# A change to a kernel

A Trainium2 kernel in raw Bass. Each change is traced through the code before it is run; then its result is given, and at the end why.

## The inputs

From the reference program:

~~~python
kernel_name = 'mk_conv_seq_d4_conv_nhwc768_r2_fec910'
~~~

The reference program's inputs, by name, type and shape:

~~~text
x: float32 [2, 64, 64, 384]
L0_conv_w1: float32 [2, 8, 48, 48]
L0_conv_b1: float32 [2, 8, 48]
L0_conv_w2: float32 [2, 8, 48, 48]
L0_conv_b2: float32 [2, 8, 48]
L1_conv_w1: float32 [2, 8, 48, 48]
L1_conv_b1: float32 [2, 8, 48]
L1_conv_w2: float32 [2, 8, 48, 48]
L1_conv_b2: float32 [2, 8, 48]
L2_conv_w1: float32 [8, 48, 48, 2]
L2_conv_b1: float32 [8, 48, 2]
L2_conv_w2: float32 [8, 48, 48, 2]
L2_conv_b2: float32 [8, 48, 2]
L3_conv_w1: float32 [2, 8, 48, 48]
L3_conv_b1: float32 [2, 8, 48]
L3_conv_w2: float32 [2, 8, 48, 48]
L3_conv_b2: float32 [2, 8, 48]
~~~

## The kernel

This version passes the check below. Parts that the changes do not touch are left out, as marked.

~~~python
import numpy as np
B, H, W, C = 2, 64, 64, 384
NB = 8
BS = C // NB
P = 128
NT = C // P
HP = H // 2
KW = W // 2 + 1
Q = 64
TOK = H * W
BANK = 512
BANKS = 8
ONE = BS
HALF = 64
MROWS = HALF + BS
LAMBDA = 0.01
S1_GROUP = 3
S1_UNITS = -(-HP // S1_GROUP)
T_GROUP = BANK // P
T1_UNITS = -(-KW // T_GROUP)
M_GROUP = BANK // H
M_SIZES = [M_GROUP, M_GROUP, 6, 6, 5]
STEPS = NB // 2 * len(M_SIZES)
TB = BS // NT
INV_UNITS = Q * H // BANK
S5_ORDER = [*range(1, INV_UNITS), 0]
TILE_PARTS = 4
PAIRS = -(-KW // 2)
EVEN = C // 2 + 1
MIDDLE = P // 2 + 1
PREP_OPERANDS, PREP_STEPS = 6, 10
VECTOR_DIFFS = 2
TAIL = 3 * INV_UNITS
def group(n, size, total):
    return n * size, min(size, total - n * size)
def forward_order():
    s1 = [[("S1", t, g) for g in range(S1_UNITS)] for t in range(NT)]
    t1 = [[("T1", t, g) for g in range(T1_UNITS)] for t in range(NT)]
    return s1[0] + s1[1] + t1[0] + s1[2] + t1[1] + t1[2]
def inverse_order():
    s5, t2, s6 = ([[(s, t, u) for u in units] for t in range(NT)]
                  for s, units in (("S5", S5_ORDER), ("T2", range(INV_UNITS)), ("S6", range(INV_UNITS))))
    return s5[0] + s5[1] + t2[0] + t2[1] + s6[0] + s5[2] + s6[1] + t2[2] + s6[2]
def step_of(n):
    g = n // (NB // 2)
    return n % (NB // 2), sum(M_SIZES[:g]), M_SIZES[g]
def s2_units(n):
    return -(-step_of(n)[2] // T_GROUP)
def s2_group(n, u):
    return group(u, -(-step_of(n)[2] // s2_units(n)), step_of(n)[2])
def conv_order():
    mid = []
    for n in range(STEPS + 2):
        if n < STEPS:
            mid += [("S2", n, u) for u in range(s2_units(n))]
        for lag, s in ((1, "S3"), (2, "S4")):
            if 0 <= n - lag < STEPS:
                mid += [(s, n - lag, 0), (s, n - lag, 1)]
    return forward_order() + mid + inverse_order()
def hartley_order():
    def cols(m):
        return range(group(m, 2, KW)[1])
    mid = [("F2", 0, k) for k in cols(0)] + [("CF", 0)]
    for m in range(PAIRS):
        mid += [("TJ", m, 0), ("TJ", m, 1)]
        if m + 1 < PAIRS:
            mid += [("F2", m + 1, k) for k in cols(m + 1)]
        mid += [("H1", m, 0), ("H1", m, 1)]
        if m + 1 < PAIRS:
            mid += [("CF", m + 1)]
        mid += [("H2", m)]
        if m > 0:
            mid += [("CI", m - 1, "even"), ("CI", m - 1, "odd")]
    mid += [("CI", PAIRS - 1, "even"), ("CI", PAIRS - 1, "odd")]
    return forward_order() + mid + inverse_order()
class Counts:
    VECTOR = {"S4", "T2", "S6", "CF", "H2", ("CI", "odd")}
    SCALAR = {"S1", "S2", "S3", "F2", "TJ", "H1", ("CI", "even"), "S5 of tile 2"}
    def __init__(self, order):
        self.order = order
        self.unit, self.by, self.emptied = {}, {}, {}
        self.bank, self.before, holds = {}, {}, {}
        skip = -len(order) % BANKS
        jump = order.index(("T1", 0, 0))
        for n, key in enumerate(order):
            b = (n if n < jump else n + skip) % BANKS
            self.bank[key], self.before[key] = b, holds.get(b)
            holds[b] = key
        self.vec = self.act = 0
        for n, key in enumerate(order):
            self.unit[key] = n
            kinds = {key[0], (key[0], key[-1]), f"{key[0]} of tile {key[1]}"}
            self.by[key] = ("vec" if kinds & self.VECTOR else "act" if kinds & self.SCALAR
                            else ("vec", "act")[key[2] % 2])
            if self.by[key] == "vec":
                self.vec += 1
                self.emptied[key] = self.vec
            else:
                self.act += 1
                self.emptied[key] = self.act
        self.fills = len(order)
def slots():
    return np.array([NT * m + t for t in range(NT) for m in range(TB)])
def constants():
    def cos(a, n):
        return np.cos(2 * np.pi * (a % n) / n).round(17) + 0.0
    def sin(a, n):
        a = a % n
        s = np.sin(2 * np.pi * a / n)
        return np.where((2 * a) % n == 0, 0.0, s)
# ... lines 111 to 142 left out
    odd = np.zeros(C, bool)
# ... lines 144 to 148 left out
    inv_c = np.zeros((2, HALF, NB // 2, C))
# ... lines 150 to 155 left out
def build(nc, x, consts, fwd_c_dram, inv_c_dram, conv_w3, conv_w4, conv_bias, l1_w3, l1_w3_bias, l1_q, l1_e, l1_t,
# ... lines 157 to 162 left out
    ALU = mybir.AluOpType
    ACT = mybir.ActivationFunctionType
    conv, dht = Counts(conv_order()), Counts(hartley_order())
    ctx = ExitStack()
    with ctx:
        def sb(name, shape):
            return ctx.enter_context(nc.sbuf_tensor(name, shape, F32))
        def sem(name):
            return ctx.enter_context(nc.semaphore(name))
        def dram(name, shape):
            return nc.dram_tensor(name, shape, F32, kind="Internal").ap()
# ... lines 174 to 176 left out
        l1_first = dram("l1_first", (MROWS, NB * MROWS))
        l1_second = dram("l1_second", (MROWS, NB * HALF))
        X = sb("X", [P, NT, HP, P])
        mid_at = nc.sbuf_base
        mid = sb("mid", [P, NB * HALF * KW])
        D = sb("D", [P, KW, C])
        ring = sb("ring", [P, 2 * P * KW])
        const = sb("const", [P, consts.shape[1]])
        Bpad = mid[:, 0:NB * HALF * KW].rearrange("p (k b s) -> p k b s", b=NB, s=HALF)
        Bpair = mid[:, 0:NB * HALF * KW].rearrange("p (k a n) -> p k a n", a=NB // 2, n=P)
        Bm = mid[:, 0:KW * C].rearrange("p (k c) -> p k c", c=C)
        tables = mid[:, KW * C:KW * C + (NT + NB // 2) * C]
        warm = sb("warm", [P, 2 + NT])
        def cst(name):
            at, n = const_at[name]
            return const[:, at:at + n]
        identity, dft_w, dft_h, dft_h_uv = (cst(n) for n in ("identity", "dft_w", "dft_h", "dft_h_uv"))
        def A(t):
            return ring[:, (t % 2) * P * KW:(t % 2 + 1) * P * KW].rearrange("p (r k) -> p r k", k=KW)
        def E(t):
            at = (t % 2) * P * HP
            return ring[:, at:at + P * HP].rearrange("p (r h) -> p r h", h=HP)
# ... lines 199 to 201 left out
        inv_w_parts = ctx.enter_context(nc.sbuf_tensor("inv_w_parts", [P, 2, 2, P], F32R))
        def G(t, part):
            return g_parts[part][:, (t % 2) * HP * P:(t % 2 + 1) * HP * P]
        def in_ring(sizes):
            at, views = 0, []
            for n in sizes:
                views.append(ring[:, at:at + n])
                at += n
            assert at <= 2 * P * KW
            return views
        W3, W4 = NB * MROWS, NB * 2 * BS
        modes0, modes1, hidden0, hidden1, clip0, clip1, w3, w4, bias = in_ring([2 * BANK] * 4 + [M_GROUP * BS] * 2 + [W3, W4, NB])
        modes, hidden, clip = (modes0, modes1), (hidden0, hidden1), (clip0, clip1)
        assert 4 * 2 * BANK + 2 * M_GROUP * BS >= P * KW
        w3 = w3.rearrange("p (b r) -> p b r", r=MROWS)
        w4 = w4.rearrange("p (b r) -> p b r", r=2 * BS)
        UV, J0, J1, pair0, pair1, hid0, hid1, shrunk0, shrunk1, clip_l1, w3_l1, w4_l1, flipped0, flipped1 = in_ring(
            [NT * P, NB * MROWS, NB * MROWS] + [BANK] * 7 + [NB * MROWS, NB * HALF, C, C])
        assert NT * P + 2 * NB * MROWS + 7 * BANK >= P * KW
        UV = UV.rearrange("p (t n) -> p t n", n=P)
        J = [v.rearrange("p (b r) -> p b r", r=MROWS) for v in (J0, J1)]
        pair, hid, shrunk, flipped = (pair0, pair1), (hid0, hid1), (shrunk0, shrunk1), (flipped0, flipped1)
        w3_l1 = w3_l1.rearrange("p (b r) -> p b r", r=MROWS)
        w4_l1 = w4_l1.rearrange("p (b r) -> p b r", r=HALF)
        fwd_c = tables[:, 0:NT * C].rearrange("p (t c) -> p t c", c=C)
        inv_c = tables[:, NT * C:].rearrange("p (g c) -> p g c", c=C)
        def tile_in_D(t):
            return Dflat[:, t * HP * P:(t + 1) * HP * P]
        def tile_in_X(t):
            return X[:, t].rearrange("p h c -> p (h c)")
        Dflat = D[:, :, :].rearrange("p k c -> p (k c)")
        Xflat = X[:, :, :, :].rearrange("p t h c -> p (t h c)")
        prep, prep_at, at = {}, {}, 0
# ... lines 235 to 240 left out
        def load_prep(eng, first, src, loaded):
            parts, n_rows, n = src.shape
            dst = Xflat[0:n_rows, prep_at[first]:prep_at[first] + parts * n]
            eng.dma_start(dst.rearrange("p (a c) -> p a c", c=n), src.rearrange("a p c -> p a c")).then_inc(loaded, 16)
        bank = [ctx.enter_context(nc.psum_tensor(f"bank{i}", [P, BANK], F32)) for i in range(BANKS)]
        filled = sem("filled")
        vec_emptied = sem("vec_emptied")
        act_emptied = sem("act_emptied")
        high_written = sem("high_written")
        matrix_high = sem("matrix_high")
        matrix_low = sem("matrix_low")
        clipped = sem("clipped")
        consts_loaded = sem("consts_loaded")
        prep_loaded = sem("prep_loaded")
        prep_t_loaded = sem("prep_t_loaded")
        prep_v_loaded = sem("prep_v_loaded")
        prep_v_step = sem("prep_v_step")
        prep_step = sem("prep_step")
# ... lines 259 to 262 left out
        tables_loaded = sem("tables_loaded")
# ... lines 264 to 280 left out
        def wait_stored(eng, t, results, differences):
            if results > 0:
                eng.wait_ge(stored[t], 16 * TILE_PARTS * results)
            if differences > 0:
                eng.wait_ge(difference_stored[t], 16 * differences)
        def part_rows(c):
            return slice(c * HP // TILE_PARTS, (c + 1) * HP // TILE_PARTS)
        def rows(a):
            return a.rearrange("(h p) c -> p h c", p=P)
        class Pass:
            def __init__(self, layer, plan, number, fills, vec, act, copies=None):
                self.t2_units = number * (NT * INV_UNITS)
                self.copies = copies
                self.layer, self.plan = layer, plan
                self.fills, self.vec, self.act = fills, vec + BANKS, act + 1
                self.scale_in = 1.0 if layer in (0, 1) else 0.5 / H
                self.scale_out = [1.0 / TOK, 2.0 / (B * TOK * C), 2.0 / H, 1.0 / H][layer]
                self.inv_h = cst("inv_h_dht" if layer == 1 else "inv_h")
                self.inv_w = inv_w_parts[:, 1 if layer == 1 else 0]
            def bank(self, key):
                return bank[self.plan.bank[key]]
            def fill_of(self, key):
                return self.fills + self.plan.unit[key] + 1
            def wait_filled(self, eng, key):
                eng.wait_ge(filled, self.fill_of(key))
            def wait_emptied(self, eng, *keys):
                for engine, emptied, before in (("vec", vec_emptied, self.vec), ("act", act_emptied, self.act)):
                    counts = [self.plan.emptied[key] for key in keys if self.plan.by[key] == engine]
                    if counts:
                        eng.wait_ge(emptied, before + max(counts))
            def wait_bank(self, pe, key, *others):
                before = self.plan.before[key]
                if before is None:
                    pe.wait_ge(vec_emptied, self.vec - BANKS + self.plan.bank[key] + 1)
                    self.wait_emptied(pe, *others)
                else:
                    self.wait_emptied(pe, *others, before)
            def wait_all(self, eng, stage, t):
                self.wait_emptied(eng, *[key for key in self.plan.order if key[:2] == (stage, t)])
        def pass_l0(i):
            return Pass(0, conv, i, i * conv.fills, i * conv.vec, i * conv.act, i * NT + NT)
        def pass_l1(i):
            return Pass(1, dht, i + 2, i * dht.fills + 2 * conv.fills, i * dht.vec + 2 * conv.vec,
                        i * dht.act + 2 * conv.act, i * NT + (B + 1) * NT)
        def pass_l23(i, layer):
            n = layer - 2
            return Pass(layer, conv, i * 2 + (4 + n), i * (2 * conv.fills) + (2 * conv.fills + 2 * dht.fills + n * conv.fills),
                        i * (2 * conv.vec) + (2 * conv.vec + 2 * dht.vec + n * conv.vec),
                        i * (2 * conv.act) + (2 * conv.act + 2 * dht.act + n * conv.act), i * NT + (2 * B + 1) * NT)
        def mlp_passes_before(i, layer):
            return i if layer == 0 else i * 2 + layer
        CLIPS = 2 * STEPS
        def clips_before(i, layer):
            if layer == 0:
                return i * CLIPS
            if layer == 1:
                return i * PAIRS + 2 * CLIPS
            return i * (2 * CLIPS) + (2 * PAIRS + layer * CLIPS)
        block = ctx.enter_context(nc.Block())
        @block.sync
        def _(sp):
            sp.dma_start(const[:, :], consts).then_inc(consts_loaded, 16)
            def load(src, t):
                dst = tile_in_D(t).rearrange("p (h c) -> p h c", c=P)
                for c, loaded in enumerate(x_loaded[t]):
                    h = part_rows(c) if t == 0 else slice(0, HP)
                    sp.dma_start(dst[:, h], rows(src)[:, h, t * P:(t + 1) * P]).then_inc(loaded, 16)
            def store_difference(n, t):
                sp.wait_ge(differed[t], TILE_PARTS * n)
                sp.dma_start(rows(second_in)[:, :, t * P:(t + 1) * P], X[:, t]).then_inc(difference_stored[t], 16)
            for i in range(B):
                if i > 0:
                    sp.wait_ge(filled, pass_l0(i).fills - TAIL)
                for t in range(NT):
                    load(x[i], t)
            sp.wait_ge(filled, pass_l1(0).fills - TAIL)
            for t in range(NT):
                wait_stored(sp, t, 1, 0)
                load(after_l0[0], t)
            def load_tables(p):
                sp.wait_ge(filled, p.fills)
                sp.dma_start(tables[:, 0:NT * C], fwd_c_dram).then_inc(tables_loaded, 16)
                sp.dma_start(tables[:, NT * C:], inv_c_dram).then_inc(tables_loaded, 16)
            load_tables(pass_l1(0))
            for t in range(NT - 1):
                store_difference(1, t)
            for t in range(NT):
                wait_stored(sp, t, B, 0)
            for i in range(B):
                p = pass_l1(i)
                if i > 0:
                    sp.wait_ge(filled, p.fills - TAIL)
                    for t in range(NT):
                        wait_stored(sp, t, B, 1)
                        load(second_in, t)
                    load_tables(p)
                p.wait_filled(sp, ("T1", 1, T1_UNITS - 1))
                image = after_l0[i].rearrange("(h w) c -> h w c", w=W)
                for m in range(PAIRS):
# ... lines 380 to 418 left out
            def free_tiles(results, differences):
                for t in range(NT):
                    wait_stored(pool, t, results, differences)
                    nc.gpsimd.memset(warm[:, 2 + t:3 + t], 0.0).then_inc(x_free[t], 1)
            def store_part(dst, t, c):
                h = part_rows(c)
                pool.dma_start(rows(dst)[:, h, t * P:(t + 1) * P], X[:, t, h]).then_inc(stored[t], 16)
            def store(p, dst, results, differences):
                for t in range(NT):
                    for c in range(TILE_PARTS):
                        p.wait_emptied(pool, ("S6", t, (c + 1) * INV_UNITS // TILE_PARTS - 1))
                        store_part(dst, t, c)
                free_tiles(results, differences)
# ... lines 432 to 444 left out
            def zero_pads(p):
                if p.fills > 0:
                    pool.wait_ge(filled, p.fills)
                nc.gpsimd.memset(Bpad[:, :, :, BS:], 0.0).then_inc(pads_zeroed, 1)
# ... lines 449 to 484 left out
        def _(pe):
# ... lines 486 to 501 left out
                def t1(t):
                    p.wait_all(pe, "S1", t)
                    for g in range(T1_UNITS):
                        key = ("T1", t, g)
                        p.wait_bank(pe, key)
                        k0, nk = group(g, T_GROUP, KW)
                        for k in range(nk):
                            mm = nc.tensor.transpose(p.bank(key)[:, k * P:(k + 1) * P], A(t)[:, :, k0 + k], identity)
                        mm.then_inc(filled, 1)
# ... lines 511 to 516 left out
            def inverse(p):
                def s5(t):
                    for u in S5_ORDER:
                        key = ("S5", t, u)
                        kws = [0, KW - 1, 1, 2, 3] if u == 0 else range(4 * u, 4 * u + 4)
                        steps = [n for n in range(STEPS) if n % (NB // 2) == NB // 2 - 1
                                 and step_of(n)[1] <= max(kws)]
                        p.wait_bank(pe, key, *([("S4", steps[-1], 1)] if t == 0 and p.layer != 1 else []))
                        at = 0
                        for k in kws:
                            rhs = p.inv_h[:, 2 * H:3 * H] if k in (0, KW - 1) else p.inv_h[:, 0:2 * H]
                            n = rhs.shape[1]
                            mm = nc.tensor.matmul(p.bank(key)[:, at:at + n], D[:, k, t * P:(t + 1) * P], rhs,
                                                  start=True, stop=True)
                            at += n
                        mm.then_inc(filled, 1)
                def t2(t):
                    p.wait_all(pe, "S5", t)
                    for u in range(INV_UNITS):
                        key = ("T2", t, u)
                        p.wait_bank(pe, key)
                        for k in range(T_GROUP):
                            mm = nc.tensor.transpose(p.bank(key)[:, k * P:(k + 1) * P], E(t)[:, :, u * T_GROUP + k],
                                                     identity)
                        mm.then_inc(filled, 1)
                def s6(t):
                    if t == 0:
                        pe.wait_ge(matrix_low, 2)
                    for u in range(INV_UNITS):
                        key = ("S6", t, u)
                        p.wait_bank(pe, key, ("T2", t, u))
                        products = ((0, 0), (1, 0), (0, 1))
                        for n, (matrix, g) in enumerate(products):
                            mm = nc.tensor.matmul(p.bank(key)[:, :], p.inv_w[:, matrix],
                                                  G(t, g)[:, u * BANK:(u + 1) * BANK],
                                                  start=n == 0, stop=n == len(products) - 1)
                        mm.then_inc(filled, 1)
                s5(0)
                s5(1)
                t2(0)
                t2(1)
                s6(0)
                s5(2)
                s6(1)
                t2(2)
                s6(2)
            def mlp(p, i):
                def s2(n):
                    a, k0, nk = step_of(n)
                    for u in range(s2_units(n)):
                        key = ("S2", n, u)
                        at, cols = s2_group(n, u)
                        units = sorted({(k0 + at) // T_GROUP, (k0 + at + cols - 1) // T_GROUP})
                        p.wait_bank(pe, key, *([("T1", NT - 1, g) for g in units] if a == 0 else []))
                        for k in range(cols):
                            mm = nc.tensor.matmul(p.bank(key)[:, k * P:(k + 1) * P], Bpair[:, k0 + at + k, a], dft_h,
                                                  start=True, stop=True)
                        mm.then_inc(filled, 1)
                def s3(n):
                    a, _, nk = step_of(n)
                    p.wait_emptied(pe, ("S2", n, s2_units(n) - 1))
                    for b in range(2):
                        key = ("S3", n, b)
                        p.wait_bank(pe, key)
                        nc.tensor.matmul(p.bank(key)[0:MROWS, 0:nk * H], w3[:, 2 * a + b],
                                         modes[n % 2][:, b * BANK:b * BANK + nk * H],
                                         start=True, stop=True).then_inc(filled, 1)
                def s4(n):
                    a, _, nk = step_of(n)
                    for b in range(2):
                        key = ("S4", n, b)
                        p.wait_bank(pe, key)
                        p.wait_emptied(pe, ("S3", n, b))
                        for k in range(-(-nk // 2)):
                            mm = nc.tensor.matmul(p.bank(key)[:, k * 2 * BS:(k + 1) * 2 * BS],
                                                  hidden[n % 2][0:MROWS, b * BANK + k * P:b * BANK + (k + 1) * P],
                                                  w4[0:MROWS, 2 * a + b], start=True, stop=True)
                        mm.then_inc(filled, 1)
# ... lines 595 to 605 left out
            def hartley(p, i):
                def f2(m):
                    k0, nk = group(m, 2, KW)
                    pe.wait_ge(folded, i * PAIRS + (m + 1))
                    for k in range(nk):
                        key = ("F2", m, k)
                        p.wait_bank(pe, key)
                        for t in range(NT):
                            mm = nc.tensor.matmul(p.bank(key)[:, t * P:(t + 1) * P], Bm[:, k0 + k, t * P:(t + 1) * P],
                                                  dft_h_uv, start=True, stop=True)
                        mm.then_inc(filled, 1)
                def cf(m):
                    key, nk = ("CF", m), group(m, 2, KW)[1]
                    p.wait_bank(pe, key)
                    p.wait_emptied(pe, ("F2", m, nk - 1))
                    for t in range(NT):
                        mm = nc.tensor.matmul(p.bank(key)[0:nk * H, 0:C], UV[:, t, 0:nk * H], fwd_c[:, t],
                                              start=t == 0, stop=t == NT - 1)
                    mm.then_inc(filled, 1)
                def tj(m):
                    p.wait_emptied(pe, ("CF", m))
                    pe.wait_ge(flipped_placed, i * PAIRS + (m + 1))
                    for half in range(2):
                        key = ("TJ", m, half)
                        p.wait_bank(pe, key)
                        for b in range(4):
                            mm = nc.tensor.transpose(p.bank(key)[0:MROWS, b * P:(b + 1) * P], J[m % 2][:, half * 4 + b],
                                                     identity)
                        mm.then_inc(filled, 1)
                def h1(m):
                    nk = group(m, 2, KW)[1]
                    for half in range(2):
                        key = ("H1", m, half)
                        p.wait_bank(pe, key)
                        p.wait_emptied(pe, ("TJ", m, half))
                        for b in range(4):
                            mm = nc.tensor.matmul(p.bank(key)[0:MROWS, b * P:b * P + nk * H],
                                                  w3_l1[0:MROWS, half * 4 + b], pair[half][0:MROWS, b * P:b * P + nk * H],
                                                  start=True, stop=True)
                        mm.then_inc(filled, 1)
                def h2(m):
                    key, nk = ("H2", m), group(m, 2, KW)[1]
                    p.wait_bank(pe, key)
                    p.wait_emptied(pe, ("H1", m, 1))
                    for b in range(NB):
                        row, g = b % 2 * HALF, b // 2
                        mm = nc.tensor.matmul(p.bank(key)[row:row + HALF, g * P:g * P + nk * H], w4_l1[0:MROWS, b],
                                              hid[b // 4][0:MROWS, b % 4 * P:b % 4 * P + nk * H],
                                              start=True, stop=True)
                    mm.then_inc(filled, 1)
                def ci(m):
                    p.wait_emptied(pe, ("H2", m))
                    n = group(m, 2, KW)[1] * H
                    for part, cols in (("even", slice(0, EVEN)), ("odd", slice(EVEN, C))):
                        key = ("CI", m, part)
                        p.wait_bank(pe, key)
                        for g in range(NB // 2):
                            mm = nc.tensor.matmul(p.bank(key)[0:n, 0:cols.stop - cols.start],
                                                  shrunk[m % 2][:, g * P:g * P + n], inv_c[:, g, cols],
                                                  start=g == 0, stop=g == NB // 2 - 1)
                        mm.then_inc(filled, 1)
                f2(0)
                pe.wait_ge(tables_loaded, i * 32 + 32)
                cf(0)
                pe.wait_ge(pads_written, i * 2 + 2)
                pe.wait_ge(l1_weights_loaded, i * 32 + 32)
                for m in range(PAIRS):
                    tj(m)
                    if m + 1 < PAIRS:
                        f2(m + 1)
                    h1(m)
                    if m + 1 < PAIRS:
                        cf(m + 1)
                    h2(m)
                    if m > 0:
                        ci(m - 1)
                ci(PAIRS - 1)
                p.wait_emptied(pe, ("CI", PAIRS - 1, "even"))
                p.wait_emptied(pe, ("CI", PAIRS - 1, "odd"))
            pe.wait_ge(prep_step, PREP_OPERANDS)
            for b in range(NB):
                mm = nc.tensor.matmul(bank[BANKS - 1][0:MROWS, b * BS:(b + 1) * BS],
                                      prep["q"][0:BS, b * MROWS:(b + 1) * MROWS], prep["e"][0:BS, b * BS:(b + 1) * BS],
                                      start=True, stop=True)
            mm.then_inc(prep_product, 1)
            pe.wait_ge(consts_loaded, 16)
            with pe.Fori(0, B) as i:
# ... lines 693 to 696 left out
            def joined(t, c, n, loads):
                pe.wait_ge(mixed[t], (n - 1) * len(x_loaded[t]) + c + 1)
                pe.wait_ge(x_loaded[t][c], loads)
            with pe.Fori(0, B) as i:
# ... lines 701 to 709 left out
                p = pass_l23(i, 3)
                forward(p, lambda t, c: None)
                mlp(p, i)
                inverse(p)
        def empty_forward(p, eng, me, copy, emptied, between=None):
            for key in p.plan.order:
                if key[0] not in ("S1", "T1") or p.plan.by[key] != me:
                    continue
                stage, t, g = key
                p.wait_filled(eng, key)
                if stage == "S1":
                    h0, nh = group(g, S1_GROUP, HP)
                    dst = A(t)[:, :, :].rearrange("p (a h) k -> p h a k", h=HP)[:, h0:h0 + nh]
                    src = p.bank(key)[:, 0:nh * 4 * KW].rearrange("p (h a k) -> p h a k", a=4, k=KW)
                else:
                    k0, nk = group(g, T_GROUP, KW)
                    if p.layer == 1:
                        dst = Bm[:, k0:k0 + nk, t * P:(t + 1) * P]
                        src = p.bank(key)[:, 0:nk * P].rearrange("p (k c) -> p k c", c=P)
                    else:
                        dst = Bpad[:, k0:k0 + nk, :, t * TB:(t + 1) * TB]
                        src = p.bank(key)[:, 0:nk * P].rearrange("p (k b c) -> p k b c", b=NB, c=TB)
                copy(dst, src).then_inc(emptied, 1)
                if between is not None:
                    between(key)
        def empty_inverse(p, eng, me, copy, emptied):
            for key in p.plan.order:
                if key[0] not in ("S5", "T2", "S6") or (p.plan.by[key] != me and key[0] != "T2"):
                    continue
                stage, t, u = key
                p.wait_filled(eng, key)
                if stage == "S5":
                    dst = E(t).rearrange("p (j q) h -> p q j h", j=2)[:, 8 * u:8 * u + 8]
                    copy(dst, p.bank(key)[:, :].rearrange("p (q j h) -> p q j h", j=2, h=HP)).then_inc(emptied, 1)
                elif stage == "T2":
                    high, low = (G(t, part)[:, u * BANK:(u + 1) * BANK] for part in range(2))
                    if me == "act":
                        copy(high, p.bank(key)[:, :]).then_inc(high_written, 1)
                    else:
                        eng.wait_ge(high_written, p.t2_units + (t * INV_UNITS + u + 1))
                        nc.vector.tensor_tensor(low, p.bank(key)[:, :], high, ALU.subtract).then_inc(emptied, 1)
                else:
                    rows4 = X[:, t, 4 * u:4 * u + 4].rearrange("p h c -> p (h c)")
                    nc.vector.scalar_tensor_tensor(out=rows4, in0=p.bank(key)[:, :], scalar=p.scale_out, in1=rows4,
                                                   op0=ALU.mult, op1=ALU.add).then_inc(emptied, 1)
        @block.scalar
        def _(act):
            def copy(dst, src):
                return nc.scalar.activation(dst, src, ACT.Copy)
# ... lines 759 to 771 left out
            def mlp(p, i):
                for n in range(STEPS + 1):
# ... lines 774 to 790 left out
                    if n > 0:
                        a, _, nk = step_of(n - 1)
                        for b in range(2):
                            key, lo, blk = ("S3", n - 1, b), b * BANK, 2 * a + b
                            p.wait_filled(act, key)
                            nc.scalar.activation(hidden[(n - 1) % 2][0:MROWS, lo:lo + nk * H],
                                                 p.bank(key)[0:MROWS, 0:nk * H], ACT.Relu,
                                                 bias=bias[0:MROWS, blk:blk + 1]).then_inc(act_emptied, 1)
            def hartley(p, i):
                def f2(m):
                    for k in range(group(m, 2, KW)[1]):
                        key = ("F2", m, k)
                        p.wait_filled(act, key)
                        cols = slice(k * H, (k + 1) * H)
                        src = p.bank(key)[:, 0:NT * P].rearrange("p (t a n) -> p t a n", a=2, n=H)
                        copy(UV[HALF:P, 0, cols], src[HALF:P, 0, 1]).then_inc(v_placed, 1)
                        copy(UV[0:HALF, 0, cols], src[0:HALF, 0, 0])
                        copy(UV[:, 1, cols], src[:, 1, 0])
                        copy(UV[:, 2, cols], src[:, 2, 1])
                        act.wait_ge(v_placed, i * KW + (2 * m + k + 1))
                        copy(UV[HALF:MIDDLE, 0, cols], src[HALF:MIDDLE, 0, 0]).then_inc(act_emptied, 1)
                def ci(m):
                    key = ("CI", m, "even")
                    p.wait_filled(act, key)
                    k0, nk = group(m, 2, KW)
                    for k in range(nk):
                        src, dst = p.bank(key)[k * H:(k + 1) * H, 0:EVEN], D[0:H, k0 + k]
                        copy(dst[:, 0:MIDDLE], src[:, 0:MIDDLE])
                        copy(dst[:, P:2 * P], src[:, MIDDLE:])
                        copy(dst[:, P - 1:P - MIDDLE + 1:-1], src[:, 1:MIDDLE - 1])
                        last = copy(dst[:, C - 1:2 * P - 1:-1], src[:, MIDDLE:])
                    last.then_inc(act_emptied, 1)
                f2(0)
                for m in range(PAIRS):
# ... lines 825 to 867 left out
        def _(vec):
            def copy(dst, src):
                return nc.vector.tensor_copy(dst, src)
            def clip_to(p, key, held, src, clips, done):
                p.wait_filled(vec, key)
                if done is not None:
                    vec.wait_ge(vec_emptied, p.vec + done)
                nc.vector.tensor_scalar(held, src, -LAMBDA, LAMBDA, ALU.max, ALU.min).then_inc(clipped, 1)
                vec.wait_ge(clipped, clips)
            def set_signs(p, i):
                vec.wait_ge(weights_loaded, mlp_passes_before(i, p.layer) * 48 + 48)
                for w, end in ((w3, P), (w4, MROWS)):
                    nc.vector.tensor_scalar(w[HALF:end, :, 0:BS], w[HALF:end, :, 0:BS], -1.0, None,
                                            ALU.mult).then_inc(weights_signed, 1)
            def copy_residual(p, t, frees, loads, mixes):
                vec.wait_ge(x_free[t], frees)
                for loaded in x_loaded[t]:
                    vec.wait_ge(loaded, loads)
                if mixes:
                    vec.wait_ge(mixed[t], mixes * len(x_loaded[t]))
                nc.vector.tensor_copy(tile_in_X(t), tile_in_D(t)).then_inc(residual, 1)
            def mlp(p, i, copy_input=None):
# ... lines 890 to 896 left out
                for n in range(STEPS):
                    a, k0, nk = step_of(n)
                    pairs = -(-nk // 2)
                    for b in range(2):
                        key = ("S4", n, b)
                        cols = pairs * 2 * BS
                        src, held = p.bank(key)[:, 0:cols], clip[b][:, 0:cols]
                        clip_to(p, key, held, src, clips + (2 * n + b + 1),
                                p.plan.emptied[("S4", n - 1, b)] if n else None)
                        src, held = (v.rearrange("p (k a t c) -> p k a t c", a=2, t=NT, c=TB) for v in (src, held))
                        for part in range(2):
                            half, n_of_part = slice(part * H, (part + 1) * H), (nk + 1 - part) // 2
                            for ri in range(2):
                                dst = Dtiles[ri * H:(ri + 1) * H, k0 + part:k0 + nk:2, :, 2 * a + b]
                                moved = nc.vector.tensor_tensor(dst, src[half, 0:n_of_part, ri], held[half, 0:n_of_part, ri],
                                                                ALU.subtract)
                        moved.then_inc(vec_emptied, 1)
            def fold(p, i, m):
                k0, nk = group(m, 2, KW)
                p.wait_emptied(vec, ("T1", NT - 1, (k0 + nk - 1) // T_GROUP))
                b = Bm[:, k0:k0 + nk]
                ranges = ((b[:, :, 1:P - MIDDLE + 1], b[:, :, P - 1:MIDDLE - 1:-1]),
                          (b[:, :, P:2 * P], b[:, :, C - 1:2 * P - 1:-1]))
                for low, high in ranges:
                    nc.vector.tensor_tensor(high, low, high, ALU.subtract).then_inc(subtracted, 1)
                vec.wait_ge(subtracted, i * (2 * PAIRS) + (2 * m + 2))
                for low, high in ranges:
                    last = nc.vector.scalar_tensor_tensor(out=low, in0=low, scalar=2.0, in1=high,
                                                          op0=ALU.mult, op1=ALU.subtract)
                last.then_inc(folded, 1)
            def hartley(p, i, copy_input):
                clips = clips_before(i, 1)
                p.wait_filled(vec, ("T1", NT - 1, T1_UNITS - 1))
                both = ring[:, NT * P:NT * P + 2 * NB * MROWS].rearrange("p (b r) -> p b r", r=MROWS)
                nc.vector.memset(both[:, :, ONE:ONE + 1], 1.0).then_inc(pads_written, 1)
                nc.vector.memset(both[:, :, ONE + 1:HALF], 0.0).then_inc(pads_written, 1)
                def cf(m):
                    key, n = ("CF", m), group(m, 2, KW)[1] * H
                    p.wait_filled(vec, key)
                    copy(J[m % 2][0:n, :, 0:BS],
                         p.bank(key)[0:n, 0:C].rearrange("p (b c) -> p b c", c=BS)).then_inc(vec_emptied, 1)
                def ci(m):
                    key = ("CI", m, "odd")
                    p.wait_filled(vec, key)
                    k0, nk = group(m, 2, KW)
                    for k in range(nk):
                        src, dst = p.bank(key)[k * H:(k + 1) * H, 0:C - EVEN], D[H:P, k0 + k]
                        copy(dst[:, MIDDLE:P], src[:, 0:P - MIDDLE])
                        copy(dst[:, 2 * P:], src[:, P - MIDDLE:])
                        nc.vector.tensor_scalar(dst[:, P - MIDDLE:0:-1], src[:, 0:P - MIDDLE], -1.0, None, ALU.mult)
                        last = nc.vector.tensor_scalar(dst[:, 2 * P - 1:P - 1:-1], src[:, P - MIDDLE:], -1.0, None,
                                                       ALU.mult)
                    last.then_inc(vec_emptied, 1)
                cf(0)
                for t in range(NT):
                    copy_input(t)
                vec.wait_ge(residual, p.copies)
                for c in (0, MIDDLE - 1):
                    nc.vector.memset(D[H:P, :, c:c + 1], 0.0)
                for m in range(PAIRS):
                    if m + 1 < PAIRS:
                        cf(m + 1)
                    if m + 2 < PAIRS:
                        fold(p, i, m + 2)
                    key, n = ("H2", m), group(m, 2, KW)[1] * H
                    src, held, dst = (v.rearrange("p (g n) -> p g n", n=P)[:, :, 0:n]
                                      for v in (p.bank(key)[:, :], clip_l1, shrunk[m % 2]))
                    clip_to(p, key, held, src, clips + (m + 1), p.plan.emptied[("H2", m - 1)] if m else None)
                    nc.vector.tensor_tensor(dst, src, held, ALU.subtract).then_inc(vec_emptied, 1)
                    if m > 0:
                        ci(m - 1)
                ci(PAIRS - 1)
            def mix(n, last):
                for t in range(NT):
                    last.wait_emptied(vec, ("S6", t, INV_UNITS - 1))
                    for c, loaded in enumerate(x_loaded[t]):
                        vec.wait_ge(loaded, 16 * (B * n + 1))
# ... lines 974 to 977 left out
                for t in range(VECTOR_DIFFS):
                    vec.wait_ge(mixed[t], n * len(x_loaded[t]))
                    if n == 1:
                        vec.wait_ge(x_free[t], B + 1)
# ... lines 982 to 985 left out
            def step(ins):
                nonlocal steps
                steps += 1
                ins.then_inc(prep_step, 1)
            def after_steps():
                vec.wait_ge(prep_step, steps)
            def blocks(name, r):
                return prep[name].rearrange("p (b r) -> p b r", r=r)
# ... lines 994 to 1086 left out
def kernel(x, **weights):
# ... lines 1088 to 1096 left out
    parts, fwd_c, inv_c = constants()
    const_at, at = {}, 0
# ... lines 1099 to 1117 left out
    ins = [nc.dram_tensor(n, a.shape, mybir.dt.float32, kind="ExternalInput").ap() for n, a in arrays.items()]
    out = nc.dram_tensor("out", (B, TOK, C), mybir.dt.float32, kind="ExternalOutput").ap()
# ... lines 1120 to 1123 left out
~~~

## The check

Each version is built for the chip and then run in the instruction-level simulator with its race detector on. The run must end, and the outputs must be finite and agree with the reference within bounds. A version can fail by a data race, a semaphore race, a deadlock, NaN or inf, wrong values, a read of memory that it has not written, or a refusal by the build. The simulator fills memory that was never written with NaN and refuses most reads of bytes that still belong to an earlier tile.

## Change 1, to the kernel above

~~~diff
--- before.py
+++ after.py
@@ -70,12 +70,13 @@
             mid += [("CF", m + 1)]
         mid += [("H2", m)]
         if m > 0:
-            mid += [("CI", m - 1, "even"), ("CI", m - 1, "odd")]
-    mid += [("CI", PAIRS - 1, "even"), ("CI", PAIRS - 1, "odd")]
+            mid += [("CI", m - 1)]
+    mid += [("CI", PAIRS - 1)]
     return forward_order() + mid + inverse_order()
 class Counts:
-    VECTOR = {"S4", "T2", "S6", "CF", "H2", ("CI", "odd")}
-    SCALAR = {"S1", "S2", "S3", "F2", "TJ", "H1", ("CI", "even"), "S5 of tile 2"}
+    VECTOR = {"S4", "T2", "S6", "CF", "H2"}
+    SCALAR = {"S1", "S2", "S3", "F2", "TJ", "H1", "S5 of tile 2"}
+    BOTH = {"CI"}
     def __init__(self, order):
         self.order = order
         self.unit, self.by, self.emptied = {}, {}, {}
@@ -89,15 +90,15 @@
         self.vec = self.act = 0
         for n, key in enumerate(order):
             self.unit[key] = n
-            kinds = {key[0], (key[0], key[-1]), f"{key[0]} of tile {key[1]}"}
-            self.by[key] = ("vec" if kinds & self.VECTOR else "act" if kinds & self.SCALAR
-                            else ("vec", "act")[key[2] % 2])
-            if self.by[key] == "vec":
+            kinds = {key[0], f"{key[0]} of tile {key[1]}"}
+            self.by[key] = (("vec", "act") if kinds & self.BOTH else ("vec",) if kinds & self.VECTOR
+                            else ("act",) if kinds & self.SCALAR else (("vec", "act")[key[2] % 2],))
+            if "vec" in self.by[key]:
                 self.vec += 1
-                self.emptied[key] = self.vec
-            else:
+                self.emptied[key, "vec"] = self.vec
+            if "act" in self.by[key]:
                 self.act += 1
-                self.emptied[key] = self.act
+                self.emptied[key, "act"] = self.act
         self.fills = len(order)
 def slots():
     return np.array([NT * m + t for t in range(NT) for m in range(TB)])
@@ -180,12 +181,13 @@
         mid_at = nc.sbuf_base
         mid = sb("mid", [P, NB * HALF * KW])
         D = sb("D", [P, KW, C])
+        ring_at = nc.sbuf_base
         ring = sb("ring", [P, 2 * P * KW])
         const = sb("const", [P, consts.shape[1]])
         Bpad = mid[:, 0:NB * HALF * KW].rearrange("p (k b s) -> p k b s", b=NB, s=HALF)
         Bpair = mid[:, 0:NB * HALF * KW].rearrange("p (k a n) -> p k a n", a=NB // 2, n=P)
         Bm = mid[:, 0:KW * C].rearrange("p (k c) -> p k c", c=C)
-        tables = mid[:, KW * C:KW * C + (NT + NB // 2) * C]
+        tables = mid[:, KW * C:KW * C + (NT + NB) * C]
         warm = sb("warm", [P, 2 + NT])
         def cst(name):
             at, n = const_at[name]
@@ -215,16 +217,26 @@
         assert 4 * 2 * BANK + 2 * M_GROUP * BS >= P * KW
         w3 = w3.rearrange("p (b r) -> p b r", r=MROWS)
         w4 = w4.rearrange("p (b r) -> p b r", r=2 * BS)
-        UV, J0, J1, pair0, pair1, hid0, hid1, shrunk0, shrunk1, clip_l1, w3_l1, w4_l1, flipped0, flipped1 = in_ring(
-            [NT * P, NB * MROWS, NB * MROWS] + [BANK] * 7 + [NB * MROWS, NB * HALF, C, C])
+        UV, J0, J1, pair0, pair1, hid0, hid1, _, _, _, clip_l1, w3_l1, w4_l1, flipped0, flipped1 = in_ring(
+            [NT * P, NB * MROWS, NB * MROWS] + [BANK] * 8 + [NB * MROWS, NB * HALF, C, C])
         assert NT * P + 2 * NB * MROWS + 7 * BANK >= P * KW
         UV = UV.rearrange("p (t n) -> p t n", n=P)
         J = [v.rearrange("p (b r) -> p b r", r=MROWS) for v in (J0, J1)]
-        pair, hid, shrunk, flipped = (pair0, pair1), (hid0, hid1), (shrunk0, shrunk1), (flipped0, flipped1)
+        pair, hid, flipped = (pair0, pair1), (hid0, hid1), (flipped0, flipped1)
+        shrunk_at = ring_at + (NT * P + 2 * NB * MROWS + 4 * BANK) * 4
+        in_turns = [nc.alloc_sbuf_tensor_at(f"shrunk_{n}", [P, BANK], F32R, offset=shrunk_at + n * BANK * 4)
+                    for n in range(3)]
+        in_turns.append(ctx.enter_context(nc.sbuf_tensor("shrunk_3", [P, BANK], F32R)))
+        shrunk = (in_turns[0:2], in_turns[2:4])
         w3_l1 = w3_l1.rearrange("p (b r) -> p b r", r=MROWS)
         w4_l1 = w4_l1.rearrange("p (b r) -> p b r", r=HALF)
         fwd_c = tables[:, 0:NT * C].rearrange("p (t c) -> p t c", c=C)
-        inv_c = tables[:, NT * C:].rearrange("p (g c) -> p g c", c=C)
+        inv_c_at = mid_at + (KW + NT) * C * 4
+        inv_c_whole = tables[:, (NT + NB // 2) * C:]
+        inv_c_parts = [nc.alloc_sbuf_tensor_at(f"inv_c_{name}", [P, NB // 2 * C], F32R,
+                                               offset=inv_c_at + n * NB // 2 * C * 4)
+                       for n, name in enumerate(("high", "low"))]
+        inv_c = [v[:, :].rearrange("p (g c) -> p g c", c=C) for v in inv_c_parts]
         def tile_in_D(t):
             return Dflat[:, t * HP * P:(t + 1) * HP * P]
         def tile_in_X(t):
@@ -249,6 +261,10 @@
         high_written = sem("high_written")
         matrix_high = sem("matrix_high")
         matrix_low = sem("matrix_low")
+        whole_written = sem("whole_written")
+        shrunk_high = sem("shrunk_high")
+        inv_c_high = sem("inv_c_high")
+        inv_c_low = sem("inv_c_low")
         clipped = sem("clipped")
         consts_loaded = sem("consts_loaded")
         prep_loaded = sem("prep_loaded")
@@ -305,7 +321,7 @@
                 eng.wait_ge(filled, self.fill_of(key))
             def wait_emptied(self, eng, *keys):
                 for engine, emptied, before in (("vec", vec_emptied, self.vec), ("act", act_emptied, self.act)):
-                    counts = [self.plan.emptied[key] for key in keys if self.plan.by[key] == engine]
+                    counts = [self.plan.emptied[key, engine] for key in keys if engine in self.plan.by[key]]
                     if counts:
                         eng.wait_ge(emptied, before + max(counts))
             def wait_bank(self, pe, key, *others):
@@ -360,7 +376,7 @@
             def load_tables(p):
                 sp.wait_ge(filled, p.fills)
                 sp.dma_start(tables[:, 0:NT * C], fwd_c_dram).then_inc(tables_loaded, 16)
-                sp.dma_start(tables[:, NT * C:], inv_c_dram).then_inc(tables_loaded, 16)
+                sp.dma_start(inv_c_whole, inv_c_dram).then_inc(tables_loaded, 16)
             load_tables(pass_l1(0))
             for t in range(NT - 1):
                 store_difference(1, t)
@@ -654,16 +670,14 @@
                                               start=True, stop=True)
                     mm.then_inc(filled, 1)
                 def ci(m):
+                    key, n = ("CI", m), group(m, 2, KW)[1] * H
+                    p.wait_bank(pe, key)
                     p.wait_emptied(pe, ("H2", m))
-                    n = group(m, 2, KW)[1] * H
-                    for part, cols in (("even", slice(0, EVEN)), ("odd", slice(EVEN, C))):
-                        key = ("CI", m, part)
-                        p.wait_bank(pe, key)
-                        for g in range(NB // 2):
-                            mm = nc.tensor.matmul(p.bank(key)[0:n, 0:cols.stop - cols.start],
-                                                  shrunk[m % 2][:, g * P:g * P + n], inv_c[:, g, cols],
-                                                  start=g == 0, stop=g == NB // 2 - 1)
-                        mm.then_inc(filled, 1)
+                    products = [(g, a, b) for g in range(NB // 2) for a, b in ((0, 0), (1, 0), (0, 1))]
+                    for at, (g, a, b) in enumerate(products):
+                        mm = nc.tensor.matmul(p.bank(key)[0:n, 0:C], shrunk[m % 2][a][:, g * P:g * P + n],
+                                              inv_c[b][:, g], start=at == 0, stop=at == len(products) - 1)
+                    mm.then_inc(filled, 1)
                 f2(0)
                 pe.wait_ge(tables_loaded, i * 32 + 32)
                 cf(0)
@@ -677,11 +691,12 @@
                     if m + 1 < PAIRS:
                         cf(m + 1)
                     h2(m)
+                    if m == 1:
+                        pe.wait_ge(inv_c_low, i + 1)
                     if m > 0:
                         ci(m - 1)
                 ci(PAIRS - 1)
-                p.wait_emptied(pe, ("CI", PAIRS - 1, "even"))
-                p.wait_emptied(pe, ("CI", PAIRS - 1, "odd"))
+                p.wait_emptied(pe, ("CI", PAIRS - 1))
             pe.wait_ge(prep_step, PREP_OPERANDS)
             for b in range(NB):
                 mm = nc.tensor.matmul(bank[BANKS - 1][0:MROWS, b * BS:(b + 1) * BS],
@@ -713,7 +728,7 @@
                 inverse(p)
         def empty_forward(p, eng, me, copy, emptied, between=None):
             for key in p.plan.order:
-                if key[0] not in ("S1", "T1") or p.plan.by[key] != me:
+                if key[0] not in ("S1", "T1") or me not in p.plan.by[key]:
                     continue
                 stage, t, g = key
                 p.wait_filled(eng, key)
@@ -734,7 +749,7 @@
                     between(key)
         def empty_inverse(p, eng, me, copy, emptied):
             for key in p.plan.order:
-                if key[0] not in ("S5", "T2", "S6") or (p.plan.by[key] != me and key[0] != "T2"):
+                if key[0] not in ("S5", "T2", "S6") or (me not in p.plan.by[key] and key[0] != "T2"):
                     continue
                 stage, t, u = key
                 p.wait_filled(eng, key)
@@ -810,7 +825,7 @@
                         act.wait_ge(v_placed, i * KW + (2 * m + k + 1))
                         copy(UV[HALF:MIDDLE, 0, cols], src[HALF:MIDDLE, 0, 0]).then_inc(act_emptied, 1)
                 def ci(m):
-                    key = ("CI", m, "even")
+                    key = ("CI", m)
                     p.wait_filled(act, key)
                     k0, nk = group(m, 2, KW)
                     for k in range(nk):
@@ -902,7 +917,7 @@
                         cols = pairs * 2 * BS
                         src, held = p.bank(key)[:, 0:cols], clip[b][:, 0:cols]
                         clip_to(p, key, held, src, clips + (2 * n + b + 1),
-                                p.plan.emptied[("S4", n - 1, b)] if n else None)
+                                p.plan.emptied[("S4", n - 1, b), "vec"] if n else None)
                         src, held = (v.rearrange("p (k a t c) -> p k a t c", a=2, t=NT, c=TB) for v in (src, held))
                         for part in range(2):
                             half, n_of_part = slice(part * H, (part + 1) * H), (nk + 1 - part) // 2
@@ -936,11 +951,12 @@
                     copy(J[m % 2][0:n, :, 0:BS],
                          p.bank(key)[0:n, 0:C].rearrange("p (b c) -> p b c", c=BS)).then_inc(vec_emptied, 1)
                 def ci(m):
-                    key = ("CI", m, "odd")
+                    key = ("CI", m)
                     p.wait_filled(vec, key)
+                    vec.wait_ge(act_emptied, p.act + p.plan.emptied[key, "act"])
                     k0, nk = group(m, 2, KW)
                     for k in range(nk):
-                        src, dst = p.bank(key)[k * H:(k + 1) * H, 0:C - EVEN], D[H:P, k0 + k]
+                        src, dst = p.bank(key)[k * H:(k + 1) * H, EVEN:C], D[H:P, k0 + k]
                         copy(dst[:, MIDDLE:P], src[:, 0:P - MIDDLE])
                         copy(dst[:, 2 * P:], src[:, P - MIDDLE:])
                         nc.vector.tensor_scalar(dst[:, P - MIDDLE:0:-1], src[:, 0:P - MIDDLE], -1.0, None, ALU.mult)
@@ -951,6 +967,11 @@
                 for t in range(NT):
                     copy_input(t)
                 vec.wait_ge(residual, p.copies)
+                vec.wait_ge(tables_loaded, i * 32 + 32)
+                copy(inv_c_parts[0][:, :], inv_c_whole).then_inc(inv_c_high, 1)
+                vec.wait_ge(inv_c_high, i + 1)
+                nc.vector.tensor_tensor(inv_c_parts[1][:, :], inv_c_whole, inv_c_parts[0][:, :],
+                                        ALU.subtract).then_inc(inv_c_low, 1)
                 for c in (0, MIDDLE - 1):
                     nc.vector.memset(D[H:P, :, c:c + 1], 0.0)
                 for m in range(PAIRS):
@@ -959,10 +980,14 @@
                     if m + 2 < PAIRS:
                         fold(p, i, m + 2)
                     key, n = ("H2", m), group(m, 2, KW)[1] * H
-                    src, held, dst = (v.rearrange("p (g n) -> p g n", n=P)[:, :, 0:n]
-                                      for v in (p.bank(key)[:, :], clip_l1, shrunk[m % 2]))
-                    clip_to(p, key, held, src, clips + (m + 1), p.plan.emptied[("H2", m - 1)] if m else None)
-                    nc.vector.tensor_tensor(dst, src, held, ALU.subtract).then_inc(vec_emptied, 1)
+                    src, held, high, low = (v.rearrange("p (g n) -> p g n", n=P)[:, :, 0:n] for v in
+                                            (p.bank(key)[:, :], clip_l1, *(v[:, :] for v in shrunk[m % 2])))
+                    clip_to(p, key, held, src, clips + (m + 1), p.plan.emptied[("H2", m - 1), "vec"] if m else None)
+                    nc.vector.tensor_tensor(held, src, held, ALU.subtract).then_inc(whole_written, 1)
+                    vec.wait_ge(whole_written, i * PAIRS + (m + 1))
+                    copy(high, held).then_inc(shrunk_high, 1)
+                    vec.wait_ge(shrunk_high, i * PAIRS + (m + 1))
+                    nc.vector.tensor_tensor(low, held, high, ALU.subtract).then_inc(vec_emptied, 1)
                     if m > 0:
                         ci(m - 1)
                 ci(PAIRS - 1)
~~~

### Trace

1. The diff, hunk by hunk.
- `hartley_order`: two CI keys per pair become one `("CI", m)`.
- `Counts`: adds `BOTH`; `by` becomes a tuple; `emptied` is keyed by (key, engine).
- Buffers: `ring_at` is new; `tables` grows to NT+NB rows of C. The ring gets one more BANK. `shrunk` becomes four F32R tensors, three over the ring and one new. `inv_c` becomes F32R high and low over `mid`.
- Semaphores: `whole_written`, `shrunk_high`, `inv_c_high`, `inv_c_low`.
- `wait_emptied` filters by membership. `load_tables` sends `inv_c_dram` to `inv_c_whole`.
- PE `ci`: twelve F32R products into one bank, after a wait on `inv_c_low` at m == 1.
- Filters in `empty_forward` and `empty_inverse`; scalar and vector `ci` share one bank; vector splits `inv_c` and `shrunk`.

2. Counts and banks. PAIRS = 17, so the order loses 17 fills. Each old pair gave one act and one vec count; a `BOTH` key gives one of each, so the engine totals stay. PE runs `h2(m)` then `ci(m - 1)`, as the order does. `skip = -len(order) % BANKS` is recomputed, so the last eight keys, `s6[2]` (INV_UNITS = 8), still lie in banks 0 to 7. That is what `self.vec - BANKS + self.plan.bank[key] + 1` expects. The jump comes after 22 S1 units, so no later key has `before` None. Two-element keys never reach `key[2]`: CF, H2 and CI are all in sets. The counts agree.

3. Ring sizes: 384 + 896 + 896 = 2176; eight BANKs reach 6272; w3_l1 7168; w4_l1 7680; flipped 8064 and 8448. The ring is 2·128·33 = 8448, so the assert holds with equality. The three unnamed slots start at 2176 + 4·512 = 4224, exactly the offset in `shrunk_at`, and end at 5760 where `clip_l1` begins. No overlap with a live neighbour.

4. Does `shrunk` touch A or E while they are live? 4224 is the start of A(1). T1 of tile 1 has finished reading A(1) before T1 of tile 2, and H2 fills come later still; vector waits on H2's fill. E(1) spans 4096 to 8192 and is written only after S5 fills of tile 1, which PE issues after `ci(PAIRS - 1)`. The moved `w3_l1`, `w4_l1` and `flipped` stay within the A(1) half. Their loads are partly unprinted; the visible gate is `p.wait_filled(sp, ("T1", 1, T1_UNITS - 1))`.

5. Tables: `mid` holds 8·64·33 = 16896 floats. KW·C = 12672, plus 11·384 = 4224, gives 16896 exactly. fwd_c covers rows 33 to 35, high 36 to 39, low 40 to 43. The offset `n * NB // 2 * C * 4` for n = 1 is 6144 bytes = 1536 floats. `inv_c_whole` starts at table row 7, which is row 40, so low lies on whole itself.

6. Is that overlay safe? Vector waits for `tables_loaded` at 32 per pass, copies whole to high, waits `inv_c_high`, then subtracts in place. The output has the address of in0 element for element, and both are 4 bytes wide. The Trainium skill warns about partial overlap in 2-port modes; `tensor_tensor` has none, and this overlap is exact. The copy's source and destination are disjoint. For i = 1 the DMA waits `filled >= p.fills`, so every earlier PE read of low and of G in this region is over. The high region, no longer written by DMA, inherits the same order through `tables_loaded`. Closed.

7. Who holds PE until high and low exist? `pe.wait_ge(inv_c_low, i + 1)` stands before `ci(0)` at m == 1, and the low subtraction follows the wait on high. Vector does this before its m loop, after `cf(0)`. Its `tables_loaded` wait needs only the DMAs that PE also needs before `cf(0)`. No cycle.

8. The shrunk chain for m = 0: clip → `clipped`, wait; held = src − held → `whole_written` 1, wait; high ← held → `shrunk_high` 1, wait; low = held − high → `vec_emptied`. Each same-engine read after a write has its semaphore, which the Trainium skill's VectorE page demands. For m = 1 the clip overwrites `held`; `done` waits for H2(0)'s count, carried by the last reader of `held`. At i = 1, m = 16 the waits are 34, after 34 increments.

9. Buffer turns: vector rewrites `shrunk[m % 2]` at pair m after H2(m) fills. PE runs `ci(m - 2)` in iteration m − 1, before H2(m), and the Trainium skill states that matmuls complete in program order, so the old reads are over. At m = 16, n = 64: only 0:64 of each group is written and only that is read.

10. Matmul legality: stationary F32R [128, n], moving F32R [128, 384], output 384 fp32 = 1536 bytes in one bank, start on the first of 12 and stop on the last. The (low, low) product alone is dropped, so nearly full precision remains. High and low are both written through F32R tensors. `inv_c` columns keep their order, so even is 0:193 and odd 193:384.

11. Now act and vector read one PSUM bank: a collision? The Trainium skill says two engines must not touch one bank and quadrant together, reads included. Act waits for the fill; vector then waits `p.act + p.plan.emptied[key, "act"]`, which act raises on its last copy of that key. That count includes all earlier act work, so they are ordered. Refill of the bank waits on both engines, because `by` now holds both for CI and `wait_emptied` filters by membership.

12. Can that wait hang? Act's `ci(m - 1)` follows TJ(m), F2(m+1), H1(m) in the counts. Those need CF(m), fold(m+1) and earlier clips, all done by vector before its `ci(m - 1)`. PE's CF(m+1) and H2(m) wait on nothing vector does later. Act's exact loop is partly unprinted. No cycle shows.

13. Vector `ci` offsets: `EVEN:C` is 191 wide, split 63 and 128 as before. Destinations in D are unchanged.

14. Space: X 49152 + mid 67584 + D 50688 + ring 33792 + inv_w_parts 2048 + shrunk_3 2048 + warm 20 = 205332 bytes. The usable space is about 208 KiB, leaving about 7,500 bytes for `const`, whose width is unprinted. Growth is only 2 KiB, so the total stays open.

15. Weighing: no fault was found. The riskiest new access is vector's read of the CI bank that act also reads; `vec.wait_ge(act_emptied, p.act + p.plan.emptied[key, "act"])` closes it. The remaining doubts are the `const` width and unprinted users of `by` or `emptied`. The forecast is a pass.

Verdict before the run: it passes the check (chance of passing: 82 in 100).

### Result

The version passed the check.

## Why change 1 passed

A near version failed with a data race:

~~~text
PsumBankConflict: PSUM bank conflict (core 0): DVE READ(bank3) and the earlier Activation READ(bank3) both use PSUM bank 3, partitions 0-31, and nothing orders them: the earlier instruction is Activation instruction #670 and engine DVE is only synchronized with Activation instructions through #666.
Prior Instruction I-8966 : ACT Activation out=[dt.float32@D_set+383:[[12672, 64], [-1, 128]]] in=[dt.float32@bank3_set+65:[[512, 64], [1, 128]], 0, 1, 0] func=ActivationFunctionType.Copy 
Current Instruction I-12641 : DVE TensorCopy wait:S[filled]>=R[DVE_tmp_12638] out=[dt.float32@D_set+811073:[[12672, 64], [1, 63]]] in=[dt.float32@bank3_set+193:[[512, 64], [1, 63]]] 
~~~

From that version to this one:

~~~diff
--- before.py
+++ after.py
@@ -954,4 +954,5 @@
                     key = ("CI", m)
                     p.wait_filled(vec, key)
+                    vec.wait_ge(act_emptied, p.act + p.plan.emptied[key, "act"])
                     k0, nk = group(m, 2, KW)
                     for k in range(nk):
~~~

The riskiest point is the single PSUM bank that replaces the separate "even" and "odd" CI banks. Act's `ci` copies columns `0:EVEN` and vector's copies `EVEN:C` of the same rows, after the same fill. The columns are disjoint, but the Trainium skill's PSUM page counts two engines on one bank and quadrant as a collision, reads included.

`vec.wait_ge(act_emptied, p.act + p.plan.emptied[key, "act"])` prevents this. Act raises that count on its last copy of the key, so vector starts only when act has left the bank. Since `by` holds both engines for CI, `wait_emptied` makes PE wait for both before refilling.

The near version lacks only that wait. Its message names a DVE read of `bank3_set+193` (193 is `EVEN`) against an Activation read of `bank3_set+65` (65 is `MIDDLE`). The destinations are `D_set+383`, and `D_set+811073`, which is 64·12672 + 65: partition 64, column 65. Both are therefore k = 0 of pair 0, act's fourth copy against vector's first. DVE had only `wait:S[filled]`, which orders it behind PE; it was "only synchronized with Activation instructions through #666", not #670. The rule is in both the message and the skill page.

The trace in hindsight. The forecast was right. Step 11 decided it: it quoted the same wait and gave the bank-and-quadrant rule for reads, which the near version's message confirms.

The recount agrees: ring 8448 floats, `mid` 16896, shrunk slots 4224 to 5760, last waits 34, and 205332 bytes for the listed buffers.

Some steps rest on left-out lines. Step 4 leans on partly unprinted loads, step 6 on where G lies, step 12 on act's full loop, and step 14 on `const` and any unprinted buffer. The pass settles that the kernel fits, ends without deadlock and stays within bounds in the simulator; behaviour on a chip is not run.

To carry over. When a change lets two engines empty different columns of one PSUM bank, check that one engine waits for the other's last read, since a shared wait on the fill does not order the two readers and disjoint columns do not help. Check also that the refill is ordered after both engines' reads.
